# Reordering of the tail of the first attention layer: last rows' maxima and norms, fp16 split conversions, and the start of the next layer's projections on PE, ACT and DVE

A Trainium2 kernel in raw Bass, reviewed for correctness before it was run.

## The reference

~~~python
import numpy as np
import jax
import jax.numpy as jnp
def _softmax(x, axis=-1):
    return jax.nn.softmax(x, axis=axis)
def _gelu(x):
    return jax.nn.gelu(x, approximate=True)
def _silu(x):
    return jax.nn.silu(x)
def _sigmoid(x):
    return jax.nn.sigmoid(x)
def _layernorm(x, axis=-1, eps=1e-05):
    m = jnp.mean(x, axis=axis, keepdims=True)
    v = jnp.var(x, axis=axis, keepdims=True)
    return (x - m) / jnp.sqrt(v + eps)
def _scatter_add(tgt, idx, src, axis=0):
    return tgt.at[idx].add(src)
def _segment_sum(src, seg, n):
    return jax.ops.segment_sum(src, seg, n)
kernel_name = 'mk_adj_resnorm_d4_adj_r2_275dcd'
def setup_inputs(seed: int=0):
    np.random.seed(seed)
    _w = jnp.asarray
    def _rec_inputs():
        import jax
        import jax.numpy as jnp
        _gk = jax.random.key(seed)
        x = -0.0002928 + 1 * jax.random.normal(jax.random.fold_in(_gk, 1), (2048, 256), jnp.float32)
        _w = (1.0 + jnp.arange(2048, dtype=jnp.float32)) ** (-0.5)
        _w = _w / _w.mean()
        _pij = jnp.clip(0.00195312 * _w[:, None] * _w[None, :], 0.0, 1.0)
        _a = jax.random.uniform(jax.random.fold_in(_gk, 2), (2048, 2048)) < _pij
        _af = _a.astype(jnp.float32)
        adj = _af
        return (x, adj)
    x, adj = _rec_inputs()
    def _L0_gnn_setup():
        import jax, jax.numpy as jnp
        import numpy as np
        N = 4096
        D_IN = 256
        D_OUT = 256
        NEG_BIG = -9000000000000000.0
        key = jax.random.key(seed)
        kx, ka, kw, kb, kn, ke = jax.random.split(key, 6)
        x = jax.random.normal(kx, (N, D_IN), dtype=jnp.float32)
        adj = (jax.random.uniform(ka, (N, N)) > 0.9).astype(jnp.float32)
        stdv = 1.0 / np.sqrt(D_OUT)
        weight = jax.random.uniform(kw, (D_IN, D_OUT), minval=-stdv, maxval=stdv, dtype=jnp.float32)
        bias = jax.random.uniform(kb, (D_OUT,), minval=-stdv, maxval=stdv, dtype=jnp.float32)
        node_w = jax.random.uniform(kn, (D_IN, 1), minval=-1.0, maxval=1.0, dtype=jnp.float32)
        stdv_e = 1.0 / np.sqrt(D_IN)
        edge_w = jax.random.uniform(ke, (D_IN, D_IN), minval=-stdv_e, maxval=stdv_e, dtype=jnp.float32)
        return {'x': x, 'adj': adj, 'weight': weight, 'bias': bias, 'node_w': node_w, 'edge_w': edge_w}
    _L0_gnn_all = _L0_gnn_setup()
    _L0_gnn_in = {k: v for k, v in _L0_gnn_all.items() if k in ('weight', 'bias', 'node_w', 'edge_w')}
    del _L0_gnn_all
    def _L1_gnn_setup():
        import jax, jax.numpy as jnp
        import numpy as np
        N = 3072
        D_IN = 256
        D_OUT = 256
        DENSITY = 0.005
        key = jax.random.key(seed)
        ks = jax.random.split(key, 12)
        x = jax.random.normal(ks[0], (N, D_IN), dtype=jnp.float32)
        adj_a = (jax.random.uniform(ks[1], (N, N)) < DENSITY).astype(jnp.float32)
        adj_b = (jax.random.uniform(ks[2], (N, N)) < DENSITY).astype(jnp.float32)
        W_sa = jax.random.normal(ks[3], (D_IN, D_OUT), dtype=jnp.float32) * (1.414 / np.sqrt(D_IN + D_OUT))
        a_sa = jax.random.normal(ks[4], (1, 2 * D_OUT), dtype=jnp.float32) * (1.414 / np.sqrt(1 + 2 * D_OUT))
        stdv = 1.0 / np.sqrt(D_OUT)
        W_gcnb = jax.random.uniform(ks[5], (D_IN, D_OUT), minval=-stdv, maxval=stdv, dtype=jnp.float32)
        b_gcnb = jax.random.uniform(ks[6], (D_OUT,), minval=-stdv, maxval=stdv, dtype=jnp.float32)
        s = 1.0 / np.sqrt(2 * D_IN)
        Wa = jax.random.uniform(ks[7], (1, 2 * D_IN), minval=-s, maxval=s, dtype=jnp.float32)
        ba = jax.random.uniform(ks[8], (1,), minval=-s, maxval=s, dtype=jnp.float32)
        Wb = jax.random.uniform(ks[9], (1, 2 * D_IN), minval=-s, maxval=s, dtype=jnp.float32)
        bb = jax.random.uniform(ks[10], (1,), minval=-s, maxval=s, dtype=jnp.float32)
        return {'x': x, 'adj_a': adj_a, 'adj_b': adj_b, 'W_sa': W_sa, 'a_sa': a_sa, 'W_gcnb': W_gcnb, 'b_gcnb': b_gcnb, 'Wa': Wa, 'ba': ba, 'Wb': Wb, 'bb': bb}
    _L1_gnn_all = _L1_gnn_setup()
    _L1_gnn_in = {k: v for k, v in _L1_gnn_all.items() if k in ('W_sa', 'a_sa', 'W_gcnb', 'b_gcnb', 'Wa', 'ba', 'Wb', 'bb')}
    del _L1_gnn_all
    def _L2_gnn_setup():
        import jax, jax.numpy as jnp
        import numpy as np
        N = 4096
        IN_F = 256
        OUT_F = 256
        key = jax.random.key(seed)
        k_x, k_adj, k_w = jax.random.split(key, 3)
        x = jax.random.normal(k_x, (N, IN_F), dtype=jnp.float32)
        adj = jax.random.uniform(k_adj, (N, N), dtype=jnp.float32)
        stdv = 1.0 / np.sqrt(OUT_F)
        weight = jax.random.uniform(k_w, (IN_F, OUT_F), dtype=jnp.float32, minval=-stdv, maxval=stdv)
        return {'x': x, 'adj': adj, 'weight': weight}
    _L2_gnn_all = _L2_gnn_setup()
    _L2_gnn_in = {k: v for k, v in _L2_gnn_all.items() if k in ('weight',)}
    del _L2_gnn_all
    def _L3_gnn_setup():
        import jax, jax.numpy as jnp
        import numpy as np
        N, NFEAT, NHID = (4096, 256, 512)
        def _gc(x, adj, W, b):
            return adj @ (x @ W) + b
        key = jax.random.key(seed)
        ks = jax.random.split(key, 8)
        def glorot(k, shape):
            bound = 1.0 / np.sqrt(shape[0])
            return jax.random.uniform(k, shape, jnp.float32, -bound, bound)
        return {'x': jax.random.normal(ks[0], (N, NFEAT), jnp.float32), 'adj': jax.random.uniform(ks[1], (N, N), jnp.float32), 'W1': glorot(ks[2], (NFEAT, NHID)), 'b1': glorot(ks[3], (NHID,)), 'W2': glorot(ks[4], (NHID, NHID)), 'b2': glorot(ks[5], (NHID,)), 'W3': glorot(ks[6], (NHID, NFEAT)), 'b3': glorot(ks[7], (NFEAT,))}
    _L3_gnn_all = _L3_gnn_setup()
    _L3_gnn_in = {k: v for k, v in _L3_gnn_all.items() if k in ('W1', 'b1', 'W2', 'b2', 'W3', 'b3')}
    del _L3_gnn_all
    return {'x': x, 'adj': adj, 'L0_gnn_weight': _L0_gnn_in['weight'], 'L0_gnn_bias': _L0_gnn_in['bias'], 'L0_gnn_node_w': _L0_gnn_in['node_w'], 'L0_gnn_edge_w': _L0_gnn_in['edge_w'], 'L1_gnn_W_sa': _L1_gnn_in['W_sa'], 'L1_gnn_a_sa': _L1_gnn_in['a_sa'], 'L1_gnn_W_gcnb': _L1_gnn_in['W_gcnb'], 'L1_gnn_b_gcnb': _L1_gnn_in['b_gcnb'], 'L1_gnn_Wa': _L1_gnn_in['Wa'], 'L1_gnn_ba': _L1_gnn_in['ba'], 'L1_gnn_Wb': _L1_gnn_in['Wb'], 'L1_gnn_bb': _L1_gnn_in['bb'], 'L2_gnn_weight': _L2_gnn_in['weight'], 'L3_gnn_W1': _L3_gnn_in['W1'], 'L3_gnn_b1': _L3_gnn_in['b1'], 'L3_gnn_W2': _L3_gnn_in['W2'], 'L3_gnn_b2': _L3_gnn_in['b2'], 'L3_gnn_W3': _L3_gnn_in['W3'], 'L3_gnn_b3': _L3_gnn_in['b3']}
def reference(x, adj, L0_gnn_weight, L0_gnn_bias, L0_gnn_node_w, L0_gnn_edge_w, L1_gnn_W_sa, L1_gnn_a_sa, L1_gnn_W_gcnb, L1_gnn_b_gcnb, L1_gnn_Wa, L1_gnn_ba, L1_gnn_Wb, L1_gnn_bb, L2_gnn_weight, L3_gnn_W1, L3_gnn_b1, L3_gnn_W2, L3_gnn_b2, L3_gnn_W3, L3_gnn_b3):
    import jax
    import jax.numpy as jnp
    def _L0_gnn_ref(x, adj, weight, bias, node_w, edge_w):
        import jax, jax.numpy as jnp
        import numpy as np
        N = 4096
        D_IN = 256
        D_OUT = 256
        NEG_BIG = -9000000000000000.0
        node_att = jax.nn.softmax(x @ node_w, axis=0)
        h = x @ edge_w
        e = h @ h.T
        e = jnp.where(adj > 0, e, NEG_BIG)
        edge_att = jax.nn.softmax(e, axis=1)
        combined_att = node_att * edge_att
        support = x @ weight
        output = adj * combined_att @ support
        return output + bias
    def _L1_gnn_ref(x, adj_a, adj_b, W_sa, a_sa, W_gcnb, b_gcnb, Wa, ba, Wb, bb):
        import jax, jax.numpy as jnp
        import numpy as np
        N = 3072
        D_IN = 256
        D_OUT = 256
        DENSITY = 0.005
        type_sum_a = adj_a @ x
        type_sum_b = adj_b @ x
        attn_a = jax.nn.sigmoid(jnp.concatenate([type_sum_a, x], axis=1) @ Wa.T + ba)
        attn_b = jax.nn.sigmoid(jnp.concatenate([type_sum_b, x], axis=1) @ Wb.T + bb)
        h = x @ W_sa
        Hd = h.shape[1]
        s_left = h @ a_sa[0, :Hd]
        s_right = h @ a_sa[0, Hd:]
        scores = s_left[:, None] + s_right[None, :]
        e = jnp.where(adj_a != 0, jnp.exp(-jax.nn.leaky_relu(scores, 0.01)), 0.0)
        attn = e / (jnp.sum(e, axis=1, keepdims=True) + 1e-05)
        x_a = attn @ h
        x_b = adj_b @ (x @ W_gcnb) + b_gcnb
        return jax.nn.sigmoid(attn_a * x_a + attn_b * x_b)
    def _L2_gnn_ref(x, adj, weight):
        import jax, jax.numpy as jnp
        import numpy as np
        N = 4096
        IN_F = 256
        OUT_F = 256
        n = adj.shape[0]
        adj_hat = adj + jnp.eye(n, dtype=adj.dtype)
        rowsum = adj_hat.sum(axis=1)
        d_inv_sqrt = jnp.power(rowsum, -0.5)
        d_inv_sqrt = jnp.where(jnp.isinf(d_inv_sqrt), 0.0, d_inv_sqrt)
        adj_norm = adj_hat * d_inv_sqrt[:, None] * d_inv_sqrt[None, :]
        support = x @ weight
        out = adj_norm @ support
        return jax.nn.relu(out)
    def _L3_gnn_ref(x, adj, W1, b1, W2, b2, W3, b3):
        import jax, jax.numpy as jnp
        import numpy as np
        N, NFEAT, NHID = (4096, 256, 512)
        def _gc(x, adj, W, b):
            return adj @ (x @ W) + b
        h = jax.nn.relu(_gc(x, adj, W1, b1))
        h = jax.nn.relu(_gc(h, adj, W2, b2))
        return _gc(h, adj, W3, b3)
    x = _layernorm(x + _L0_gnn_ref(x, adj, L0_gnn_weight, L0_gnn_bias, L0_gnn_node_w, L0_gnn_edge_w), axis=-1)
    x = _layernorm(x + _L1_gnn_ref(x, adj, adj, L1_gnn_W_sa, L1_gnn_a_sa, L1_gnn_W_gcnb, L1_gnn_b_gcnb, L1_gnn_Wa, L1_gnn_ba, L1_gnn_Wb, L1_gnn_bb), axis=-1)
    x = _layernorm(x + _L2_gnn_ref(x, adj, L2_gnn_weight), axis=-1)
    x = _layernorm(x + _L3_gnn_ref(x, adj, L3_gnn_W1, L3_gnn_b1, L3_gnn_W2, L3_gnn_b2, L3_gnn_W3, L3_gnn_b3), axis=-1)
    return x
_drawn_inputs = setup_inputs
def setup_inputs(seed=0):
    import zlib
    import numpy as np
    out = dict(_drawn_inputs(seed))
    spreads = {}
    factors = {'L0_gnn_weight': 64.0,
     'L0_gnn_node_w': 53.394,
     'L0_gnn_edge_w': 64.0,
     'L1_gnn_a_sa': 4.119,
     'L1_gnn_b_gcnb': 4.44,
     'L1_gnn_Wa': 3.806,
     'L3_gnn_b1': 3.803,
     'L3_gnn_b2': 5.655,
     'L3_gnn_b3': 3.177}
    for name, (base, spread) in spreads.items():
        noise = np.random.default_rng([zlib.crc32(name.encode()), seed]).standard_normal(out[name].shape)
        drawn = base * np.exp(spread * noise) if base else spread * noise
        out[name] = jnp.asarray(drawn.astype(out[name].dtype))
    for name, factor in factors.items():
        out[name] = (out[name] * factor).astype(out[name].dtype)
    return out
~~~

## The kernel before

This version passed the check below.

Parts that the change does not touch are left out, as marked.

~~~python
from contextlib import ExitStack
import numpy as np
import concourse.bass as bass
from concourse import mybir
F32 = mybir.dt.float32
F32R = mybir.dt.float32r
BF16 = mybir.dt.bfloat16
F16 = mybir.dt.float16
ALU = mybir.AluOpType
ACT = mybir.ActivationFunctionType
AX_X = mybir.AxisListType.X
RMAX = bass.bass_isa.ReduceOp.max
RADD = bass.bass_isa.ReduceOp.add
HI, LO = 0, 1
class Chain:
    def __init__(self, eng, sem):
        self.eng, self.sem, self.base, self.n = eng, sem, 0, 0
    def link(self, ins):
        ins.then_inc(self.sem, 1)
        self.n += 1
        self.eng.wait_ge(self.sem, self.base + self.n)
    def enter(self, i, per_round):
# ... lines 23 to 34 left out
def build(nc, x_in, adj_in, w0_in, b0_in, node_in, edge_in, wsa_in, asa_in, wg_in, bg_in,
          wa_in, ba_in, wb_in, bb_in, wl2_in, W1_in, b1_in, W2_in, b2_in, W3_in, b3_in, out):
    N, D = x_in.shape
    HID = W1_in.shape[1]
    P = 128
    T = N // P
    KD = D // P
    KH = HID // P
    CB = 512
    B = N // CB
    TB = CB // P
    HALF = N // 2
    BIG = 2.0 ** 53
    FAR = 1.0e38
    EPS = 1e-5
    SLOPE = 0.01
    XS = 2048.0
    TOP = 16384.0
    RE = 6
    DEEP = RE // 2
    AB = 4
    PAIRS = T // 2
    G_BANK = (6, 7, 4, 5)
    AGG_TILES = (4, 3, 3, 2, 2, 2)
    AHEAD = 3
    STORED = T - TB
    ORDER = [t for k in range(TB) for t in (STORED + k, 3 * k, 3 * k + 1, 3 * k + 2)]
    ROW_BANK = (2, 3, 0, 1)
    P0 = [(what, b, f) for what, b in (("turn", 0), ("turn", 1), ("h", 0), ("turn", 2), ("h", 1), ("turn", 3), ("h", 2),
                                       ("h", 3)) for f in range(KD)]
    P0_SUP = len(P0)
    P0_GROUPS = P0_SUP + T
    TURNS, GROUP, KEPT = T // 2, 4 * KD * P, 3
    LATER_LOADED = {9: 4}
    PLACES = 75
    SUMMED = {t: t - 2 if t < TB - 1 else t - 3 for t in range(2, T) if t != TB - 1}
    HIGH_ROUND = {T - 4: range(0, 2), T - 3: range(2, 6), T - 2: range(6, 10)}
    LOW_ROUND = {T - 2: range(0, 4), T - 1: range(4, 9)}
    TURN_BANK = (4, 5, 6, 6, 6, 7, 6, 6)
    AGG_EARLY = 8
    AGG_FIRST = (2, 2, 1, 1, 1, 1)
    assert HID == CB and N == 2 * 8 * P
    def kept_banks(t):
        return range(max(TB, t + 1) // TB, B) if t < T - 1 else ()
    def banks_kept(t, last):
        return sum(len(kept_banks(r)) for r in range(t)) + sum(c <= last for c in kept_banks(t))
    def kept_places():
        until, first_at = [0] * PLACES, {}
        for r in range(T - 1):
            for c in kept_banks(r):
                tiles = range(max(TB * c, r + 1), TB * c + TB)
                at = next(s for s in range(PLACES) if len(until[s:s + len(tiles)]) == len(tiles)
                          and all(last <= r for last in until[s:s + len(tiles)]))
                until[at:at + len(tiles)] = tiles
                first_at[r, c] = at
        return first_at
    KEPT_FIRST = kept_places()
    assert [KEPT_FIRST[0, c] for c in range(1, B)] == [TB * c - TB for c in range(1, B)]
    def kept_at(t, c):
        return KEPT_FIRST[t, c // TB] + c - max(c // TB * TB, t + 1)
    def w_tiles(w):
        return w.rearrange("(k p) n -> p k n", p=P)
    def vec_row(v):
        return v.rearrange("(a n) -> a n", a=1).to_broadcast([P, v.shape[0]])
    ctx = ExitStack()
    with ctx:
        def sb(stack, name, shape, dt=F32):
            return stack.enter_context(nc.sbuf_tensor(name, shape, dt))
        def pair(stack, name, shape, dt=F32R):
            return [sb(stack, name + n, shape, dt) for n in ("_hi", "_lo")]
        def sem(name):
            return ctx.enter_context(nc.semaphore(name))
# ... lines 107 to 120 left out
        before.close()
        x16 = sb(ctx, "x16", [P, 2, T, D], F16)
        ident = sb(ctx, "ident", [P, P])
        identb = sb(ctx, "identb", [P, P], F16)
# ... lines 125 to 143 left out
        ROOM_B = KD * (2 * D + 6)
# ... lines 145 to 155 left out
        ROW_AT = {t: t % 2 if t >= 2 * TB else 0 for t in range(TB, T)}
# ... lines 157 to 178 left out
        Z = sb(lay0, "Z", [P, T])
# ... lines 180 to 197 left out
        H = pair(lay1, "H", [P, T, D + 2])
# ... lines 199 to 223 left out
        F = sb(w3, "F", [P, T, D])
# ... lines 225 to 229 left out
        G = sb(lay23, "G", [P, T + AHEAD, HID])
        lay23.close()
        lay123.close()
        ps = ctx.enter_context(nc.psum_tensor("ps", [P, 8, CB], F32))
# ... lines 234 to 244 left out
        def g16(t, part, c0=0, cols=HID):
            slot = t if t < STORED else t + AHEAD
            return G[:, slot, :].bitcast(F16)[:, part * HID + c0:part * HID + c0 + cols]
        f16 = x16[:, :, :, :].rearrange("p a t d -> p (a t d)").rearrange("p (t c) -> p t c", t=T)
        x_first, x_landed = sem("x_first"), [sem(f"x_landed{c}") for c in range(B)]
        we_landed, we_ready = sem("we_landed"), sem("we_ready")
# ... lines 251 to 267 left out
        pv_mm, pv_read, xb_ready = sem("pv_mm"), sem("pv_read"), sem("xb_ready")
        y_normed = sem("y_normed")
        var_ready, rstd_ready = sem("var_ready"), sem("rstd_ready")
        turns = sem("turns")
        act_own, dve_own, pool_own = sem("act_own"), sem("dve_own"), sem("pool_own")
        l1_done, l2_done = sem("l1_done"), sem("l2_done")
        h1_done, h2_done = sem("h1_done"), sem("h2_done")
        conv_hi, conv_lo = sem("conv_hi"), sem("conv_lo")
        agg_mm, agg_hi, agg_lo = sem("agg_mm"), sem("agg_hi"), sem("agg_lo")
        wsmax_ready, wsmax_all, w16_ready = sem("wsmax_ready"), sem("wsmax_all"), sem("w16_ready")
# ... lines 278 to 293 left out
        CREDITS = {"act": ((h_f, 2), (r_copied, 2), (relu_ready, TB)), "dve": ((h_lo, 2), (r_maxed, 2), (y2_ready, 2))}
# ... lines 295 to 297 left out
        def _(sp):
# ... lines 299 to 354 left out
            with sp.Fori(0, T // 2) as i:
                for u in range(2):
                    sp.wait_ge(y_normed, 3 * T + 2 * i + u + 1)
                    sp.dma_start(out[bass.ds((2 * i + u) * P, P), :], ob[:, u, :]).then_inc(o_stored[u], 16)
            for u in range(2):
                sp.wait_ge(o_stored[u], 16 * (T // 2))
        @block.gpsimd
        def _(pool):
# ... lines 363 to 401 left out
            def load_later(t):
# ... lines 403 to 410 left out
                nc.gpsimd.dma_start(rowb[k], adj_in[t * P:(t + 1) * P, :]).then_inc(row_landed[k], 16)
            def conv_high(t):
                pool.wait_ge(y_normed, t + 1)
                nc.gpsimd.tensor_scalar(x16[:, HI, t, :], x[:, t, :], XS, None, ALU.mult).then_inc(conv_hi, 1)
            for t in range(T):
                norm_factor(t, t % 2)
# ... lines 417 to 422 left out
                if t >= T - 3:
                    conv_high(t)
                if t == T - 3:
                    load_later(TB + 1)
# ... lines 427 to 482 left out
        def _(pe):
# ... lines 484 to 563 left out
            def turn16(g):
# ... lines 565 to 574 left out
                for i in range(2):
                    for part in (HI, LO):
                        for k in range(KD):
                            q = (2 * i + part) * KD + k
                            ins = nc.tensor.transpose(bank16(to)[:, q * P:(q + 1) * P],
                                                      x16[:, part, 2 * g + i, k * P:(k + 1) * P], identb[:, :])
                ins.then_inc(t16_mm, 1)
            def project16(g):
                if g == 0:
                    pe.wait_ge(w16_ready, 1)
# ... lines 585 to 605 left out
                    ins = nc.tensor.transpose(ps[:, 6 if b == 2 else 7, k * P:(k + 1) * P],
                                              ex[:, b * TB + k, 1:2].to_broadcast([P, P]), ident[:, :])
                ins.then_inc(sl_mm, 1)
            def aggregate_tiles(layer, b, f, jts):
                for jt in jts:
                    if jt == 0:
                        n = layer * B + b
                        if n == B + 1:
                            pe.wait_ge(g_ev, B * TB)
                        else:
                            wait_from(pe, agg_lo, (n - 1 if n <= B else n - 2) * KD + f + 1)
                    if f == 0 and isinstance(b, int) and b == 0:
                        pe.wait_ge(conv_lo, layer * T + jt + 1)
                    for part in (HI, LO):
                        ins = mm(bank(agg_bank(layer, b, f)), x16[:, part, jt, f * P:(f + 1) * P],
                                 adj(b, jt), start=(jt == 0 and part == HI),
                                 stop=(jt == T - 1 and part == LO))
                    if jt == T - 1:
                        ins.then_inc(agg_mm, 1)
            def aggregate(layer, b, f):
                aggregate_tiles(layer, b, f, range(T))
            def agg_early(*jts):
                for jt in jts:
                    if jt == 0:
                        pe.wait_ge(t16_read, 2)
                        for k in range(AB):
                            pe.wait_ge(adjT_landed[k], 16)
                    for f in range(KD):
                        aggregate_tiles(0, 0, f, (jt,))
            weighted(T - 3)
            turn16(0)
            turn16(1)
            weighted(T - 2)
            project16(0)
            weighted(T - 1)
            for g in range(1, TURNS - 1):
                turn16(g + 1)
                project16(g)
                agg_early(g - 1)
                if g == 4:
                    left_row(0)
            project16(TURNS - 1)
            agg_early(TURNS - 2, TURNS - 1)
            left_row(1)
            def attend(b, pair):
                pe.wait_ge(es_lo, b * PAIRS + pair + 1)
                for jt in (2 * pair, 2 * pair + 1):
                    for k in range(TB):
                        if jt == 0 and b:
                            pe.wait_ge(z_ready, (b - 1) * TB + k + 1)
                        for p, q in ((HI, HI), (HI, LO), (LO, HI)):
                            ins = mm(bank(k, D + 2), es[p][:, (b * T + jt) % RE, k * P:(k + 1) * P], H[q][:, jt, :],
                                     start=(jt == 0 and (p, q) == (HI, HI)), stop=(jt == T - 1 and p == LO))
                ins.then_inc(e_used, 1)
            def neighbours(b):
                pe.wait_ge(agg_lo, (b + 1) * KD)
                for k in range(TB):
                    project(bank(G_BANK[k], D + 2), agg, slice(k * P, (k + 1) * P), wgs, D + 2).then_inc(g_mm, 1)
            def block1(b):
                first, tiles = (0, AGG_TILES) if b else (AGG_EARLY, AGG_FIRST)
                wait_from(pe, g_ev, b * TB)
                if b:
                    for k in range(2):
                        pe.wait_ge(row_turned[k], 16 * rows_at(k, b * TB + TB - 1))
                for pair in range(PAIRS):
                    if pair < len(tiles):
                        for jt in range(first, first + tiles[pair]):
                            for f in range(KD):
                                aggregate_tiles(0, b, f, (jt,))
                        first += tiles[pair]
                    if b == 0 and pair == 0:
                        left_row(2)
# ... lines 678 to 791 left out
        def _(act):
# ... lines 793 to 796 left out
            def group0(n):
                act.wait_ge(p0_mm, n + 1)
                if n < P0_SUP:
                    what, b, f = P0[n]
                    to = (xT0 if what == "turn" else hT)[HI][:, f, b * CB:(b + 1) * CB]
                    run(to, bank(4 + n % 4), ACT.Copy).then_inc(p0_hi, 1)
                else:
                    run(supf[:, n - P0_SUP, :], bank(4 + n % 4, D), ACT.Copy).then_inc(p0_hi, 1)
            def make_fill(t):
                act.wait_ge(adj_landed[t % AB], 16 * (t // AB + 1))
                if t >= 2:
                    act.wait_ge(e_read, 2 * (t - 1))
                run(fill[:, t % 2, :], adjb[:, t % AB, :], ACT.Copy, scale=BIG, bias=-BIG,
                    accum_out=deg[:, t:t + 1]).then_inc(fill_ready, 1)
            def keep_row(t):
                for c in kept_banks(t):
# ... lines 813 to 815 left out
                    to = kept[:, at:at + TB * c + TB - first, :].rearrange("p a b -> p (a b)")
                    run(to if t else em[:, 1, c * CB:c * CB + CB], ps[:, c, (first - TB * c) * P:CB], ACT.Copy) \
                        .then_inc(s_kept, 1)
            def place_row0():
                act.wait_ge(s_kept, banks_kept(1, -1))
                act.wait_ge(p0_mm, P0_GROUPS)
                run(kept[:, 0:T - TB, :].rearrange("p a b -> p (a b)"), em[:, 1, CB:N], ACT.Copy).then_inc(row0_placed, 1)
            def exp_row(t):
                act.wait_ge(e_maxed, t + 1)
                run(em[:, t % 2, :], em[:, t % 2, :], ACT.Exp, bias=negm[:, t:t + 1], accum_out=Z[:, t:t + 1]) \
                    .then_inc(exp_done, 1)
            def p_high(t):
                wait_from(act, PT_landed[HI], 16 * t)
                act.wait_ge(exp_done, t + 1)
                for h in range(2):
                    cols = slice(h * HALF, (h + 1) * HALF)
                    if t:
                        act.wait_ge(p_lo, 2 * t - 1 + h)
                    run(ph[:, cols], em[:, t % 2, cols], ACT.Copy, scale=TOP).then_inc(p_hi, 1)
            for n in range(P0_SUP):
                group0(n)
# ... lines 837 to 841 left out
            for n in range(P0_SUP + 2, P0_SUP + 7):
                group0(n)
            p_high(0)
            for n in range(P0_SUP + 7, P0_GROUPS):
                group0(n)
            make_fill(1)
            place_row0()
            keep_row(1)
            act.wait_ge(node_neg, 1)
            run(nl[:, :], nl[:, :], ACT.Exp, bias=nst[:, 2:3], accum_out=nst[:, 3:4]).then_inc(node_exp, 1)
            act.wait_ge(scale_ready, 1)
            for c in range(TB):
                part0 = slice(c * T // TB, (c + 1) * T // TB)
                run(sup[:, part0, 0:D], supf[:, part0, :], ACT.Copy, scale=g1[:, 2:3]).then_inc(sup_hi, 1)
            def conv_high(tiles):
                for t in tiles:
                    if t == 0:
                        act.wait_ge(fill_ready, T - 2)
                    act.wait_ge(y_normed, t + 1)
                    run(x16[:, HI, t, :], x[:, t, :], ACT.Copy, scale=XS).then_inc(conv_hi, 1)
            make_fill(2)
            keep_row(2)
            exp_row(1)
            p_high(1)
            for t in range(2, T):
                if t > TB - 1:
                    keep_row(t)
                if t + 1 < T:
                    make_fill(t + 1)
                if t + 1 == TB - 1:
                    keep_row(t + 1)
                exp_row(t)
                p_high(t)
                conv_high(HIGH_ROUND.get(t, ()))
            conv_high(range(10, 13))
            def turned_read(g):
                act.wait_ge(t16_mm, g + 1)
                act.wait_ge(e_read, 2 * T)
                if g >= KEPT:
                    act.wait_ge(p1_mm, g - KEPT + 1)
                run(xT16[:, g % KEPT, :], bank16(TURN_BANK[g]), ACT.Copy).then_inc(t16_read, 1)
            def projected(g):
                act.wait_ge(p1_mm, g + 1)
                two, at = slice(2 * g, 2 * g + 2), 2 * (g % 2)
                own.link(run(vj[:, two, :], ps[:, at:at + 2, D:D + 1], ACT.Exp, scale=gw[:, 4:5]))
                for i in range(2):
                    t = 2 * g + i
                    run(H[HI][:, t, 0:D], bank(at + i, D), ACT.Copy, scale=vj[:, t, :]).then_inc(p1_hi, 1)
            def column(first, last):
                run(H[HI][:, first:last, D:D + 1], vj[:, first:last, :], ACT.Copy).then_inc(H_ready, 1)
            def left_row(b):
                act.wait_ge(sl_mm, b + 1)
                run(slrow[:, b * CB:(b + 1) * CB], bank(6 if b == 2 else 7), ACT.Copy).then_inc(sl_read, 1)
            def agg_high(layer, b, f):
                act.wait_ge(agg_mm, (layer * B + b) * KD + f + 1)
                run(agg[HI][:, f, :], bank(agg_bank(layer, b, f)), ACT.Copy, scale=1.0 / XS).then_inc(agg_hi, 1)
            def edge_exp(b, pair):
                n, s = b * PAIRS + pair, slice(2 * (b * PAIRS + pair) % RE, 2 * (b * PAIRS + pair) % RE + 2)
                act.wait_ge(tm_ready, 2 * (n + 1))
                wait_from(act, e_used, n + 1 - DEEP)
                own.link(run(es[HI][:, s, :], tm[:, s, :], ACT.Exp, scale=SLOPE - 1.0))
                run(tm[:, s, :], tm[:, s, :], ACT.Exp, scale=SLOPE - 1.0).then_inc(ef_ready, 1)
            def gates(b):
                act.wait_ge(g_ev, (b + 1) * TB)
                run(gate[:, :, :], gate[:, :, :], ACT.Tanh, scale=0.5).then_inc(gate_tanh, 1)
            def gated(b):
                act.wait_ge(gate_ready, b + 1)
                for k in range(TB):
                    run(g4[:, k, :], g4[:, k, :], ACT.Copy, scale=gate[:, k, 1:2]).then_inc(gated_ready, 1)
            def sigmoid(b, k):
                m = b * TB + k
                act.wait_ge(z_ready, m + 1)
                own.link(run(z[:, k, :], z[:, k, :], ACT.Tanh, scale=0.5))
                act.wait_ge(y_normed, T + m - 1)
                run(y[:, k % 2, :], z[:, k, :], ACT.Copy, scale=0.5, bias=0.5).then_inc(sig_ready, 1)
            def conv_high(layer, t, scale):
                act.wait_ge(y_normed, layer * T + t + 1)
                run(x16[:, HI, t, :], x[:, t, :], ACT.Copy, scale=scale).then_inc(conv_hi, 1)
            def block1(b):
                for pair in range(DEEP, PAIRS):
                    if b and pair - DEEP < TB:
                        sigmoid(b - 1, pair - DEEP)
                    edge_exp(b, pair)
                    if pair == 6:
                        for f in range(KD):
                            agg_high(0, b, f)
                        if b == B - 1:
                            act.wait_ge(dsc_ready, 1)
                            for t in range(2 * TB):
                                conv_high(1, t, dsc[:, t:t + 1])
                gates(b)
                if b < B - 1:
                    edge_exp(b + 1, 0)
                gated(b)
                if b < B - 1:
                    edge_exp(b + 1, 1)
                    edge_exp(b + 1, 2)
            turned_read(0)
            turned_read(1)
            projected(0)
            for g in range(1, TURNS - 1):
                turned_read(g + 1)
                projected(g)
                if g == 4:
                    left_row(0)
            edge_exp(0, 0)
            projected(TURNS - 1)
            column(0, T)
            left_row(1)
            edge_exp(0, 1)
            left_row(2)
            left_row(3)
            act.wait_ge(ex_ready, 1)
            run(wi[:, :], ex[:, :, 1], ACT.Exp, scale=SLOPE).then_inc(w_exp, 1)
            edge_exp(0, 2)
            for b in range(B):
                block1(b)
            for t in range(2 * TB, T - TB):
                conv_high(1, t, dsc[:, t:t + 1])
            sigmoid(B - 1, 0)
            sigmoid(B - 1, 1)
            sigmoid(B - 1, 2)
            conv_high(1, T - 4, dsc[:, T - 4:T - 3])
            sigmoid(B - 1, 3)
            for t in range(T - 3, T):
                conv_high(1, t, dsc[:, t:t + 1])
            act.drain().then_inc(l1_done, 1)
            def relu2(b, tiles=range(TB)):
                for k in tiles:
                    n = b * TB + k
                    act.wait_ge(o2_mm, n + 1)
                    act.wait_ge(y2_ready, 2 + n - 1)
                    run(xb[:, k % 2, :], bank(k, D), ACT.Relu, scale=dinv[:, bass.ds(n, 1)]).then_inc(relu_ready, 1)
            agg_high(1, 0, 0)
            for b in range(1, B):
                agg_high(1, b - 1, 1)
                relu2(b - 1)
# ... lines 979 to 981 left out
            for k in range(TB):
                relu2(B - 1, (k,))
                for t in range(3 * k, 3 * k + 3):
                    conv_high(2, t, XS)
            for t in range(T - TB, T):
                conv_high(2, t, XS)
            act.wait_ge(wh_landed, 80)
            for f, s in ((W1f[:, :, :], W1s), (W2f, W2s)):
                run(s[HI][:, :, :], f, ACT.Copy).then_inc(wp_hi, 1)
            act.drain().then_inc(l2_done, 1)
            act.wait_ge(l2_done, 4)
            act.wait_ge(wh_landed, 80)
            def hidden(b, o, frm, bias, scale):
                n = b * KH + o
                act.wait_ge(h_mm, n + 1)
                run(hh[HI][:, o, :], bank(frm), ACT.Relu, bias=bias[:, o:o + 1], scale=scale)
                act.wait_ge(r_maxed, 2 + n - 1)
                run(hf[:, o % 2, :], bank(frm), ACT.Relu, bias=bias[:, o:o + 1], scale=scale).then_inc(h_f, 1)
            def rows(b, to, first, width, tiles=range(TB)):
                for k in tiles:
                    act.wait_ge(r_mm, b * TB + k + 1)
                    run(tile(to, b * TB + k + first), bank(2 + k % 2, width), ACT.Copy).then_inc(r_copied, 1)
            def mid(b):
                for o in range(KH):
# ... lines 1006 to 1017 left out
            for jt in ORDER:
# ... lines 1019 to 1021 left out
                else:
                    if jt >= AHEAD:
                        act.wait_ge(c3_lo, ORDER.index(jt - AHEAD) + 1)
                    frm = G[:, jt + AHEAD, :]
                run(g16(jt, HI), frm, ACT.Copy, scale=g1[:, 2:3]).then_inc(c3_hi, 1)
            act.drain().then_inc(h1_done, 1)
            act.wait_ge(h1_done, 4)
# ... lines 1029 to 1035 left out
            for jt in ORDER:
# ... lines 1037 to 1039 left out
                else:
                    frm = F[:, jt, :]
                run(f16[:, jt, 0:D], frm, ACT.Copy, scale=g1[:, 2:3]).then_inc(c3_hi, 1)
            act.drain().then_inc(h2_done, 1)
        @block.vector
        def _(dve):
# ... lines 1046 to 1052 left out
            def low(to, frm, high):
                return tt(to, frm, high.bitcast(F32), ALU.subtract)
            def normed(m, u, to):
                dve.wait_ge(rstd_ready, m + 1)
                ts(to, y[:, u, :], mv[:, u, 0:1], rstd[:, u, 1:2], ALU.subtract, ALU.mult).then_inc(y_normed, 1)
            def y_free(m):
                dve.wait_ge(y_normed, m - 1)
            def moments(u):
                own.link(nc.vector.bn_stats(stats[:, u, :], y[:, u, :]))
# ... lines 1062 to 1079 left out
            def masked_max(t, u, h):
# ... lines 1081 to 1084 left out
                cols = slice(h * HALF, (h + 1) * HALF)
                nc.vector.tensor_tensor_reduce(out=em[:, u, cols], in0=banks, in1=fill[:, t % 2, cols], scale=1.0,
                                               scalar=-3.0e38, op0=ALU.add, op1=ALU.max,
                                               accum_out=mx[:, u, h:h + 1]).then_inc(e_read, 1)
            def p_low(t, u):
                wait_from(dve, PT_landed[LO], 16 * t)
                for h in range(2):
                    dve.wait_ge(p_hi, 2 * t + h + 1)
                    cols = slice(h * HALF, (h + 1) * HALF)
                    stt(pl[:, cols], em[:, u, cols], TOP, ph[:, cols], ALU.mult, ALU.subtract).then_inc(p_lo, 1)
            def final0(t, u):
                dve.wait_ge(exp_done, t + 1)
                own.link(ts(rowf[:, u, 0:1], negm[:, t:t + 1], BIG / 2, nl[:, t:t + 1], ALU.is_lt, ALU.mult))
# ... lines 1098 to 1103 left out
                moments(u)
            def maxima(t, u):
                dve.wait_ge(fill_ready, t + 1)
                if t == 1:
# ... lines 1108 to 1112 left out
            def weight_products():
                dve.wait_ge(wt1_landed, 7 * 16)
                for k in range(KD):
                    for g, c in ((0, D), (1, 0)):
                        own.link(nc.vector.tensor_tensor_reduce(
                            out=scr, in0=wsx[:, k, 0:D], in1=arow[:, c:c + D], scale=1.0, scalar=0.0,
                            op0=ALU.mult, op1=ALU.add, accum_out=wsx[:, k, D + g:D + g + 1]))
                nc.vector.tensor_reduce(gw[:, 0:1], wsx.rearrange("p a b -> p (a b)"), AX_X, ALU.max,
                                        apply_absolute_value=True).then_inc(wsmax_ready, 1)
            def weight_parts():
                dve.wait_ge(wsmax_all, 1)
                own.link(nc.vector.reduce_max(gw[:, 1:2], bank(4, P), AX_X))
                own.link(ts(gw[:, 3:4], gw[:, 1:2], 1e-30, 1.0 / TOP, ALU.max, ALU.mult))
                own.link(nc.vector.reciprocal(gw[:, 2:3], gw[:, 3:4]))
                own.link(ts(gw[:, 3:4], gw[:, 3:4], 1.0 / XS, None, ALU.mult))
                own.link(ts(gw[:, 4:5], gw[:, 3:4], -SLOPE, None, ALU.mult))
                own.link(ts(w16[:, HI, :, :], wsx, gw[:, 2:3], None, ALU.mult))
                stt(w16[:, LO, :, :], wsx, gw[:, 2:3], w16[:, HI, :, :], ALU.mult, ALU.subtract) \
                    .then_inc(w16_ready, 1)
            def conv_first(tiles):
                for t in tiles:
                    if t == 0:
                        dve.wait_ge(fill_ready, T)
                    dve.wait_ge(conv_hi, t + 1)
                    stt(x16[:, LO, t, :], x[:, t, :], XS, x16[:, HI, t, :], ALU.mult, ALU.subtract) \
                        .then_inc(conv_lo, 1)
            def projected(g):
                two, at = slice(2 * g, 2 * g + 2), 2 * (g % 2)
                dve.wait_ge(p1_hi, 2 * g + 2)
                ts(ex[:, two, :], ps[:, at:at + 2, D:D + 4], gw[:, 3:4], None, ALU.mult).then_inc(ex_made, 1)
                for i in range(2):
                    t = 2 * g + i
                    stt(H[LO][:, t, 0:D], bank(at + i, D), vj[:, t, :], H[HI][:, t, 0:D].bitcast(F32),
                        ALU.mult, ALU.subtract).then_inc(p1_lo, 1)
            def round0(t):
                maxima(t, t % 2)
                if t - 1 in SUMMED:
                    m = SUMMED[t - 1]
                    normed(m, m % 2, x[:, m, :])
                p_low(t - 1, (t - 1) % 2)
                conv_first(LOW_ROUND.get(t, ()))
                if t in SUMMED:
                    final0(SUMMED[t], SUMMED[t] % 2)
            maxima(0, 0)
            for t in range(T):
                n = P0_SUP + t
                dve.wait_ge(p0_hi, n + 1)
                own.link(nc.vector.tensor_copy(nl[:, t:t + 1], ps[:, 4 + n % 4, D:D + 1]))
                nc.vector.tensor_reduce(smax[:, t:t + 1], bank(4 + n % 4, D), AX_X, ALU.max,
                                        apply_absolute_value=True).then_inc(p0_lo, 1)
            nc.vector.reduce_max(nst[:, 0:1], nl[:, :], AX_X).then_inc(node_max, 1)
            dve.wait_ge(p0_lo, P0_GROUPS)
            nc.vector.reduce_max(g1[:, 0:1], smax[:, :], AX_X).then_inc(tmax_ready, 1)
            p_low(0, 0)
            maxima(1, 1)
            dve.wait_ge(node_gmax, 1)
            ts(nst[:, 2:3], nst[:, 1:2], -1.0, None, ALU.mult).then_inc(node_neg, 1)
            scale_of(1)
            for c in range(TB):
                part0 = slice(c * T // TB, (c + 1) * T // TB)
                dve.wait_ge(sup_hi, c + 1)
                stt(sup[:, part0, D:2 * D], supf[:, part0, :], g1[:, 2:3], sup[:, part0, 0:D], ALU.mult, ALU.subtract) \
                    .then_inc(sup_lo, 1)
            dve.wait_ge(node_sum, 1)
            own.link(nc.vector.reciprocal(nst[:, 3:4], nst[:, 4:5]))
            own.link(ts(nst[:, 3:4], nst[:, 3:4], g1[:, 3:4], 1.0 / TOP, ALU.mult, ALU.mult))
            own.link(ts(nl[:, :], nl[:, :], nst[:, 3:4], None, ALU.mult))
            for t in range(2, T):
                round0(t)
                if t == 4:
                    weight_products()
                if t == 7:
                    weight_parts()
            conv_first(range(9, 12))
            p_low(T - 1, 1)
            normed(T - 4, 0, x[:, T - 4, :])
            final0(T - 3, 1)
            conv_first(range(12, 13))
            normed(T - 3, 1, x[:, T - 3, :])
            for part in (HI, LO):
                own.link(nc.vector.memset(H[part][:, :, D + 1:D + 2].bitcast(F32), 0.0))
            final0(T - 2, 0)
            conv_first(range(13, 14))
            projected(0)
            normed(T - 2, 0, x[:, T - 2, :])
            conv_first(range(T - 2, T - 1))
            final0(T - 1, 1)
            projected(1)
            normed(T - 1, 1, x[:, T - 1, :])
            projected(2)
            conv_first(range(T - 1, T))
            for g in range(3, 6):
                projected(g)
            def gate_parts():
                split(wgx, wgs)
                dve.sem_inc(w_ready, 1)
                dve.wait_ge(bias1_landed, 48)
                own.link(tt(ex[:, :, 2:4], ex[:, :, 2:4], bab[:, :, :].to_broadcast([P, T, 2]), ALU.add))
                dve.sem_inc(ex_ready, 1)
                dve.wait_ge(dinv_ready, 1)
                ts(dsc[:, :], dinv[:, :], XS, None, ALU.mult).then_inc(dsc_ready, 1)
                dve.wait_ge(w_exp, 1)
                own.link(ts(wi[:, :], wi[:, :], EPS, None, ALU.mult))
            def agg_low(layer, b, f):
                dve.wait_ge(agg_hi, (layer * B + b) * KD + f + 1)
                stt(agg[LO][:, f, :], bank(agg_bank(layer, b, f)), 1.0 / XS, agg[HI][:, f, :].bitcast(F32),
                    ALU.mult, ALU.subtract).then_inc(agg_lo, 1)
            def edge_scores(b, pair):
                j0 = 2 * pair
                if b and pair == 0:
                    for k in range(2):
                        dve.wait_ge(row_turned[k], 16 * rows_at(k, b * TB + TB - 1))
                own.link(ts(nb[:, :, :], adjT[:, bass.ds(b, 1), j0:j0 + 2, :].rearrange("p a j c -> p (a j) c"), -1.0, -FAR, ALU.add, ALU.mult))
                wait_from(dve, es_lo, b * PAIRS + pair + 1 - DEEP)
                for jt in (j0, j0 + 1):
                    stt(tm[:, (b * T + jt) % RE, :], slrow[:, b * CB:(b + 1) * CB], ex[:, jt, 0:1], nb[:, jt % 2, :],
                        ALU.add, ALU.max).then_inc(tm_ready, 1)
                dve.wait_ge(tm_ready, 2 * (b * PAIRS + pair + 1))
            def edge_low(b, pair):
                n, s = b * PAIRS + pair, slice(2 * (b * PAIRS + pair) % RE, 2 * (b * PAIRS + pair) % RE + 2)
                dve.wait_ge(ef_ready, n + 1)
                wait_from(dve, e_used, n + 1 - DEEP)
                low(es[LO][:, s, :], tm[:, s, :], es[HI][:, s, :]).then_inc(es_lo, 1)
            def neighbours(b):
# ... lines 1237 to 1258 left out
            def residual(b, k):
# ... lines 1260 to 1263 left out
                if k:
                    normed(T + n - 1, (k - 1) % 2, tile(x, n - 1))
                if k == TB - 1:
                    normed(T + n, k % 2, tile(x, n))
            def block1(b):
                last = b == B - 1
# ... lines 1270 to 1288 left out
                if not last:
                    edge_scores(b + 1, 1)
                    edge_low(b + 1, 1)
                    edge_scores(b + 1, 2)
            def conv_low(layer, t, scale):
                dve.wait_ge(conv_hi, layer * T + t + 1)
                stt(x16[:, LO, t, :], x[:, t, :], scale, x16[:, HI, t, :], ALU.mult, ALU.subtract) \
                    .then_inc(conv_lo, 1)
            for k in range(AB):
# ... lines 1298 to 1300 left out
            edge_scores(0, 0)
            projected(TURNS - 2)
            edge_scores(0, 1)
            projected(TURNS - 1)
            dve.wait_ge(H_ready, 1)
            low(H[LO][:, :, D:D + 1], vj[:, :, :], H[HI][:, :, D:D + 1]).then_inc(H_ready, 1)
# ... lines 1307 to 1327 left out
            def block2(b, between=lambda k: None):
                for k in range(TB):
                    n = b * TB + k
                    dve.wait_ge(relu_ready, TB + n + 1)
                    if k >= 2:
                        normed(2 * T + n - 2, k % 2, tile(x, n - 2))
                    y_free(2 * T + n)
                    tt(y[:, k % 2, :], xb[:, k % 2, :], tile(x, n), ALU.add).then_inc(y2_ready, 1)
# ... lines 1336 to 1338 left out
                for k in (TB - 2, TB - 1):
                    normed(2 * T + b * TB + k, k % 2, tile(x, b * TB + k))
            agg_low(1, 0, 0)
            for b in range(1, B):
# ... lines 1343 to 1345 left out
            agg_low(1, B - 1, 1)
            block2(B - 1, lambda k: [conv_low(2, t, XS) for t in range(3 * k, 3 * k + 3)])
            for t in range(T - TB, T):
                conv_low(2, t, XS)
            for n, (f, s) in enumerate(((W1f[:, :, :], W1s), (W2f, W2s))):
                dve.wait_ge(wp_hi, n + 1)
# ... lines 1352 to 1404 left out
            def store3(t, u, stored):
                wait_from(dve, o_stored[u], 16 * stored)
                normed(3 * T + t, u, ob[:, u, :])
            final3(0, 0)
            final3(1, 1)
# ... lines 1410 to 1419 left out
_INS = ['x', 'adj', 'L0_gnn_weight', 'L0_gnn_bias', 'L0_gnn_node_w', 'L0_gnn_edge_w', 'L1_gnn_W_sa', 'L1_gnn_a_sa',
        'L1_gnn_W_gcnb', 'L1_gnn_b_gcnb', 'L1_gnn_Wa', 'L1_gnn_ba', 'L1_gnn_Wb', 'L1_gnn_bb', 'L2_gnn_weight',
        'L3_gnn_W1', 'L3_gnn_b1', 'L3_gnn_W2', 'L3_gnn_b2', 'L3_gnn_W3', 'L3_gnn_b3']
def kernel(**inputs):
# ... lines 1424 to 1427 left out
    for name in _INS:
        a = np.ascontiguousarray(inputs[name])
        arrays[f"in_{name}"] = a
        args.append(nc.dram_tensor(f"in_{name}", a.shape, mybir.dt.from_np(a.dtype), kind="ExternalInput").ap())
    out = nc.dram_tensor("out", inputs["x"].shape, F32, kind="ExternalOutput").ap()
# ... lines 1433 to 1435 left out
~~~

## The change

The change shortens the hand-over from layer 0 to layer 1. DVE takes the last row's masked maximum earlier and spreads the low-half conversions of `x16` between the last norms. PE runs `project16(1)` before the last weighted sum. ACT turns the first two groups before it converts tile 12, so projection work fills the wait for the last rows.

~~~diff
--- before.py
+++ after.py
@@ -68,9 +68,8 @@
     LATER_LOADED = {9: 4}
     PLACES = 75
     SUMMED = {t: t - 2 if t < TB - 1 else t - 3 for t in range(2, T) if t != TB - 1}
     HIGH_ROUND = {T - 4: range(0, 2), T - 3: range(2, 6), T - 2: range(6, 10)}
-    LOW_ROUND = {T - 2: range(0, 4), T - 1: range(4, 9)}
     TURN_BANK = (4, 5, 6, 6, 6, 7, 6, 6)
     AGG_EARLY = 8
     AGG_FIRST = (2, 2, 1, 1, 1, 1)
     assert HID == CB and N == 2 * 8 * P
@@ -636,12 +635,14 @@
             turn16(0)
             turn16(1)
             weighted(T - 2)
             project16(0)
+            project16(1)
             weighted(T - 1)
             for g in range(1, TURNS - 1):
                 turn16(g + 1)
-                project16(g)
+                if g > 1:
+                    project16(g)
                 agg_early(g - 1)
                 if g == 4:
                     left_row(0)
             project16(TURNS - 1)
@@ -872,9 +873,9 @@
                     keep_row(t + 1)
                 exp_row(t)
                 p_high(t)
                 conv_high(HIGH_ROUND.get(t, ()))
-            conv_high(range(10, 13))
+            conv_high(range(10, 12))
             def turned_read(g):
                 act.wait_ge(t16_mm, g + 1)
                 act.wait_ge(e_read, 2 * T)
                 if g >= KEPT:
@@ -937,12 +938,16 @@
                     edge_exp(b + 1, 1)
                     edge_exp(b + 1, 2)
             turned_read(0)
             turned_read(1)
+            act.wait_ge(y_normed, T - 3)
+            run(x16[:, HI, T - 4, :], x[:, T - 4, :], ACT.Copy, scale=XS).then_inc(conv_hi, 1)
             projected(0)
+            projected(1)
             for g in range(1, TURNS - 1):
                 turned_read(g + 1)
-                projected(g)
+                if g > 1:
+                    projected(g)
                 if g == 4:
                     left_row(0)
             edge_exp(0, 0)
             projected(TURNS - 1)
@@ -1149,9 +1154,8 @@
                 if t - 1 in SUMMED:
                     m = SUMMED[t - 1]
                     normed(m, m % 2, x[:, m, :])
                 p_low(t - 1, (t - 1) % 2)
-                conv_first(LOW_ROUND.get(t, ()))
                 if t in SUMMED:
                     final0(SUMMED[t], SUMMED[t] % 2)
             maxima(0, 0)
             for t in range(T):
@@ -1176,31 +1180,41 @@
             dve.wait_ge(node_sum, 1)
             own.link(nc.vector.reciprocal(nst[:, 3:4], nst[:, 4:5]))
             own.link(ts(nst[:, 3:4], nst[:, 3:4], g1[:, 3:4], 1.0 / TOP, ALU.mult, ALU.mult))
             own.link(ts(nl[:, :], nl[:, :], nst[:, 3:4], None, ALU.mult))
-            for t in range(2, T):
+            for t in range(2, T - 2):
                 round0(t)
                 if t == 4:
                     weight_products()
                 if t == 7:
                     weight_parts()
-            conv_first(range(9, 12))
+            maxima(T - 2, 0)
+            normed(T - 6, 0, x[:, T - 6, :])
+            p_low(T - 3, 1)
+            maxima(T - 1, 1)
+            final0(T - 5, 1)
+            p_low(T - 2, 0)
+            conv_first(range(0, 4))
+            normed(T - 5, 1, x[:, T - 5, :])
+            final0(T - 4, 0)
+            conv_first(range(4, 7))
             p_low(T - 1, 1)
             normed(T - 4, 0, x[:, T - 4, :])
             final0(T - 3, 1)
+            conv_first(range(7, 12))
+            normed(T - 3, 1, x[:, T - 3, :])
             conv_first(range(12, 13))
-            normed(T - 3, 1, x[:, T - 3, :])
             for part in (HI, LO):
                 own.link(nc.vector.memset(H[part][:, :, D + 1:D + 2].bitcast(F32), 0.0))
             final0(T - 2, 0)
+            projected(0)
             conv_first(range(13, 14))
-            projected(0)
             normed(T - 2, 0, x[:, T - 2, :])
+            projected(1)
             conv_first(range(T - 2, T - 1))
             final0(T - 1, 1)
-            projected(1)
+            projected(2)
             normed(T - 1, 1, x[:, T - 1, :])
-            projected(2)
             conv_first(range(T - 1, T))
             for g in range(3, 6):
                 projected(g)
             def gate_parts():
~~~

## The check

The check is the build for the chip, then a run in the instruction-level simulator with its race detector on. The run must end, and the outputs must be finite and agree with the reference within bounds. The ways it can end:

A. it passes
B. a data race: two accesses to the same memory (SBUF, PSUM or DRAM) that nothing orders, a PSUM bank conflict among them
C. a semaphore race: a wait that different increments can meet, or an increment or clear that is not ordered with a wait and can change what the wait sees
D. deadlock or hang: instructions wait on each other for ever, whether the build finds the cycle, the simulator stops, or the run times out
E. NaN or inf turns up in an output or on the way
F. wrong values: finite, but they differ from the reference by more than the check allows
G. a read of memory that was never written or still holds another tile's data, or an access out of bounds
H. the build refuses the kernel: no space, an operand or instruction that the hardware rules do not allow, or a check of the builder such as low-precision accumulation
I. the chip stops the program with an error

## The review, before the run

Constants: T = 16, KD = 2, TURNS = 8, KEPT = 3, so T-4 = 12 and T-3 = 13.

**Place of least trust: `conv_hi` around tiles 12 and 13.** Two engines increment this semaphore. ACT converts tiles 0 to 12. Pool converts 13 to 15 through its own `conv_high(t)`, whose only wait is `pool.wait_ge(y_normed, t + 1)`. DVE's `conv_first(t)` waits by count, `dve.wait_ge(conv_hi, t + 1)`, then reads `x16[:, HI, t, :]`. The count names a tile only if the increments arrive in tile order.

Before the change, DVE ran `conv_first(range(12,13))` and then `normed(T - 3, ...)`. Pool's tile 13 needs `y_normed >= 14`, which that norm supplies. So Pool could not increment until DVE had seen `conv_hi >= 13`, which ACT's tile 12 alone could complete.

After the change, DVE runs `conv_first(range(7, 12))`, `normed(T - 3, 1, ...)`, then `conv_first(range(12, 13))`.
- After `conv_first(11)`, `conv_hi` is at least 12.
- `normed(13)` raises `y_normed` to 14 and releases Pool's tile 13.
- ACT's tile 12 now sits behind `turned_read(0)` and `turned_read(1)` and waits only for `y_normed >= 13`.
- The two increments are unordered. DVE's wait for 13 can be met by Pool's tile 13 while ACT is still writing `x16[:, HI, 12, :]`.

No visible line orders Pool after ACT here. The elided lines in Pool's row loop would need a wait on `conv_hi`, which the old order did not require. ACT has two 1024-column PSUM copies ahead of its conversion, so Pool could plausibly win. The consequence would be a stale or racing read by the `stt` that makes `x16[:, LO, 12, :]`. Tile 13 itself is safe: `conv_hi >= 14` needs both increments, and Pool's tile 14 needs `normed(14)`, which follows that wait.

**Counts.** `conv_hi`: ACT 2+4+4+2+1 = 13, Pool 3, total 16. `conv_lo`: 4+3+5+1+1+1+1 = 16. The shortened loop gives `normed` 0 to 9 and `final0` 0 to 10, and the tail completes both through 15. `maxima` 14 and 15 and `p_low` 13 to 15 occur once each. `projected` and `project16` keep the order 0, 1, 2 on all engines.

**Buffers with two slots.** `y`, `mv` and `rstd` are safe: `final0(11,1)` follows `normed(9,1)`, `final0(12,0)` follows `normed(10,0)`, and each later one follows the norm two rows back. `em[:,1]` is rewritten by `maxima(15,1)` after `p_low(13,1)`, which waited for both ACT halves. That adjacency already existed in rounds 3 and 4.

**Deadlock.** `maxima(15)` needs `make_fill(15)`, which needs `e_read >= 28` from `maxima(13)`. ACT's `conv_high(11)` needs `normed(11)`, which does not depend on the turns. `turned_read(1)` needs `turn16(1)`, which needs early `conv_lo` and row 13. ACT's tile 12 needs `normed(12)`, which comes earlier on DVE. `projected(1)` needs `project16(1)`, now ahead of `weighted(15)`. `projected(2)` needs `turn16(3)` and `project16(2)`, which wait on `final0(14)` and `projected(0)`. No cycle is visible, though the waits behind `adjT_landed` are hidden.

**PSUM.** `project16(1)` uses banks 2 and 3, which are free once `e_read` reaches 32; `turned_read` waits for that. `TURN_BANK` suggests the weighted sums use banks 6 and 7.

**Overlaid SBUF.** `H` tiles 2 and 3 are now written before `weighted(15)` finishes. The old DVE memset already touched every `H` tile earlier than that, so the region should be free. `xT16` is now written before ACT has waited for `y_normed >= 13`. The explicit `e_read` wait probably covers the overlay, but the layout is hidden; this is a lesser risk of a data race.

**Shapes and numerics.** Scales, dtypes and slices are unchanged. The inlined ACT conversion uses `scale=XS` as before.

Chances: A 6%, B 16%, C 70%, D 3%, E 1%, F 2%, G 1%, H 1%, I 0%.

Forecast: C.

## The result

The version failed with a data race.

~~~text
RaceCondition: Single-core race (core 0)
WRITE(em) without proper synchronization with prior op READ(em) which is DVE instruction #259, but this WRITE is only synchronized with DVE instructions through #256.
Prior Instruction I-7616 : DVE TensorScalarPtr wait:S[p_hi]>=27 out=[dt.float16@pl_set:[[2048, 128], [1, 1024]]] in=[dt.float32@em_set+2048:[[4096, 128], [1, 1024]], 16384, dt.float16@ph_set:[[2048, 128], [1, 1024]]] op0=AluOpType.mult reverse0=False op1=AluOpType.subtract reverse1=False apply_transpose=False is_tensor_scalar_addr=False is_scalar_tensor_tensor=True is_tensor_tensor_scan=False negate_second_output=False  update:S[p_lo]++1
Current Instruction I-7623 : DVE TENSOR_TENSOR_REDUCE_ADD_MAX out=[dt.float32@em_set+2048:[[4096, 128], [1, 1024]], dt.float32@mx_set+2:[[4, 128], [1, 1]]] in=[dt.float32@ps_set:[[4096, 128], [1, 1024]], dt.bfloat16@fill_set+2048:[[4096, 128], [1, 1024]], -300000000000000000000000000000000000000, 1] isa_opcode=174 verify=True op_name=TENSOR_TENSOR_REDUCE_ADD_MAX rd1_en=True subdim=0 shape=CustomDveShape.TTSS imm2=0.0 row=1 perf_max=0 stateful=False 
~~~

## The repair

A later version passed the same check. Against the failing version:

~~~diff
--- before.py
+++ after.py
@@ -1184,31 +1184,31 @@
             for t in range(2, T - 2):
                 round0(t)
                 if t == 4:
                     weight_products()
                 if t == 7:
                     weight_parts()
             maxima(T - 2, 0)
             normed(T - 6, 0, x[:, T - 6, :])
             p_low(T - 3, 1)
+            dve.wait_ge(p_lo, 2 * T - 4)
             maxima(T - 1, 1)
             final0(T - 5, 1)
             p_low(T - 2, 0)
             conv_first(range(0, 4))
             normed(T - 5, 1, x[:, T - 5, :])
             final0(T - 4, 0)
             conv_first(range(4, 7))
             p_low(T - 1, 1)
             normed(T - 4, 0, x[:, T - 4, :])
             final0(T - 3, 1)
-            conv_first(range(7, 12))
+            conv_first(range(7, 13))
             normed(T - 3, 1, x[:, T - 3, :])
-            conv_first(range(12, 13))
             for part in (HI, LO):
                 own.link(nc.vector.memset(H[part][:, :, D + 1:D + 2].bitcast(F32), 0.0))
             final0(T - 2, 0)
             projected(0)
             conv_first(range(13, 14))
             normed(T - 2, 0, x[:, T - 2, :])
             projected(1)
             conv_first(range(T - 2, T - 1))
             final0(T - 1, 1)
~~~

## Which parts matter

Each of these was run through the same check:

- only the part of the repair at lines 1193 to 1193 (from `maxima(T - 1, 1)`) of the failing version: failed with a semaphore race ("SemaphoreRace: Pool (I-393) increments semaphore 164:conv_hi from 13 to 14 and is not ordered after DVE (I-7718)'s wait for it >= 13, which can be met by Activation (I-6285) (incremented it to 13) and also by this update: on hardware the wait may pass after either.")
- only the part of the repair at lines 1203 to 1205 (from `conv_first(range(7, 12))`) of the failing version: failed with a data race, as before

## Why

**The fault.** DVE reads `em[:, 1, :]` in `p_low(T - 3, 1)` and overwrites it in `maxima(T - 1, 1)`. In the new tail these calls are adjacent, and nothing makes DVE wait for its own read to finish.

**The message, counted out.** With T = 16, `p_low(13, 1)` waits for `p_hi` at `2 * t + h + 1`. The prior instruction waits for 27, so t = 13 and h = 0. It reads 1024 columns at `em_set+2048`, the first half of slot 1. The current instruction is a masked maximum that writes the same 1024 columns, with its accumulator at `mx_set+2`. That is u = 1, h = 0. The next write to slot 1 in code order after `p_low(13, 1)` is `maxima(15, 1)`.

The checker numbers the read as DVE instruction #259 and finds the write ordered only through #256. Issue order on DVE alone does not count as ordering here.

**What ordered the pair before.** In the old `round0(14)`, `p_low(13, 1)` was followed by `conv_first(range(0, 4))` and `final0(11, 1)`, and only then came `maxima(15, 1)`. `final0` contains `own.link(...)`. `Chain.link` increments a semaphore on a DVE instruction and makes DVE wait for it. That instruction stands after `p_low(13, 1)`, so waiting for it also orders the write after the reads. The change moved `final0(T - 5, 1)` behind `maxima(T - 1, 1)` and took this order away.

The remaining printed waits reach back too little:
- `maxima(15)` waits for `fill_ready` at 16. ACT's `make_fill(15)` comes after `p_high(13)`, whose waits on `p_lo` are 25 and 26, so they reach no further than `p_low(12)`.
- `make_fill(15)` itself waits for `e_read >= 28`, which `maxima(13)` supplies.
- `p_low`'s own waits on `p_hi` order ACT before that read. They say nothing about the write after it.

**The repair.** `dve.wait_ge(p_lo, 2 * T - 4)` waits for 28. `p_low` adds two per row, and rows 0 to 13 make 28. The last of these is the second half of row 13, so both reads of slot 1 are complete before the write. This is a real order and cures the reported race.

**The other repair lines remove a second fault.** In the failing tail, `normed(T - 3, 1, ...)` came before `conv_first(range(12, 13))`. That norm brings `y_normed` to 14 and releases Pool's `conv_high(13)`. DVE's wait for `conv_hi >= 13` could then be met by Pool's increment instead of ACT's for tile 12. `conv_first(range(7, 13))` restores the old order: DVE passes the wait for 13 before it issues the norm that frees Pool.

The runs of parts separate the two. With only the `p_lo` wait, the check stops at the semaphore race on `conv_hi`. With only the `conv_first` change, the data race appears as before. The `conv_first` lines have nothing to do with the reported failure, yet both parts are needed to pass.

**Not settled.** The message does not say which instruction is #256. Whether the second half of `em[:, 1, :]` would be reported too was not run. In rounds 3 and 4 the printed code also puts `p_low(2, 0)` directly before `maxima(4, 0)`, and the earlier version passed. What orders that pair is not in the printed lines.

## On a chip

Probably only the checker objects to the reported pair. The Trainium skill's page "VectorE: DVE Perf Modes" lets a next op that is not held start before the pipe is empty, and by its model this write is not held, since the operands here start at partition 0; but the stale data it measures between two ops is read-after-write, gone with one intervening DVE op; here the second half of `p_low` stands between this read and the write, but no measurement of write-after-read is shown. The second fault, on `conv_hi`, could do harm: by the tool's message the wait "may pass after either" increment on hardware, so DVE could read `x16[:, HI, 12, :]` before ACT has written it.

## The review in hindsight

The review reached the failing pair and closed it: "`em[:,1]` is rewritten by `maxima(15,1)` after `p_low(13,1)`, which waited for both ACT halves. That adjacency already existed in rounds 3 and 4."

The first sentence gives the order of ACT before `p_low`. The write needs the order of `p_low` before `maxima`, and no line was quoted for that. It was assumed that one engine's program order is enough.

The second sentence is true of the printed code, but it names a precedent without finding what orders it.

The printed code shows the gap. `y_free` makes DVE wait on its own `y_normed` before `y` is written again, and `Chain.link` makes it wait on its own instructions, so at these places the kernel does not rely on issue order within DVE. In the old loop, `final0(11, 1)` with its `own.link` stood between the two calls, and the diff moves it behind the write.

The forecast of C rested on a real fault. The run with only the `p_lo` wait fails with exactly the `conv_hi` race the review described, Pool's 14 against DVE's wait for 13. It was the second to surface, behind the data race.

## What to carry to other kernels

When straight-line code replaces a loop's last trips, check each reuse of a two-slot buffer even where reader and writer share an engine, and quote the wait that lies between them. A self-wait inside a helper may have been ordering an unrelated pair, and moving that helper removes the order. Where two engines increment one semaphore and a reader waits for less than their total count, also check that the second engine's increment is ordered after the counted ones, or that the second engine cannot be released before the reader has passed its wait. One change can hold both faults, and here the check named the second only once the first was repaired.
